# A change to a kernel

A Trainium2 kernel in Tile. Each change is traced through the code before it is run; then its result is given, and at the end why.

## The inputs

The reference program's inputs, by name, type and shape:

~~~text
x: float32 [6250, 256]
src: int32 [200000]
dst: int32 [200000]
L0_gnn_W: float32 [256, 256]
L0_gnn_b: float32 [256]
L0_mix_Wqkv: float32 [768, 256]
L0_mix_ln1_g: float32 [256]
L0_mix_ln1_b: float32 [256]
L0_mix_W1: float32 [256, 256]
L0_mix_b1: float32 [256]
L0_mix_W2: float32 [256, 256]
L0_mix_b2: float32 [256]
L0_mix_ln2_g: float32 [256]
L0_mix_ln2_b: float32 [256]
L0_ffn_gate_w: float32 [256, 8]
L0_ffn_gate_b: float32 [8]
L0_ffn_w1: float32 [8, 256, 1024]
L0_ffn_b1: float32 [8, 1024]
L0_ffn_w2: float32 [8, 1024, 256]
L0_ffn_b2: float32 [8, 256]
~~~

## The kernel

This version passes the check below. Parts that the changes do not touch are left out, as marked.

~~~python
from contextlib import ExitStack
import concourse.bass as bass
import concourse.tile as tile
from concourse import mybir
from concourse._compat import with_exitstack
F32 = mybir.dt.float32
BF16 = mybir.dt.bfloat16
I32 = mybir.dt.int32
U16 = mybir.dt.uint16
AF = mybir.ActivationFunctionType
OP = mybir.AluOpType
AX = mybir.AxisListType
PSUM = bass.MemoryType.PSUM
DRAM = bass.MemoryType.DRAM
P = 128
N_NODES = 6250
N_EDGES = 200000
D = 256
NB = 49
TAIL = N_NODES - (NB - 1) * P
NT = (N_EDGES + P - 1) // P
LAST = N_EDGES - (NT - 1) * P
NC = (NT + P - 1) // P
SE = 64
LP, LR = 125, 25
LN = 8
SN, ST = 112, 7
SW = 384
TRASH = 6400
AGR = TRASH + P
ND = (NB + 1) // 2
NDC = ND // 5
GN = 6
NG = 22
HID = NB * GN // 2
NGB = NB // 2
EB = 34
NGT = NGB * EB
NGC = (NGT + P - 1) // P
GB = 11
LAG = 8
SIDE = 0.56
NX = 6
FIRST = 1.2
ROW = 2 * D + 2
N_EXP = 8
DFF = 1024
CAP = 977
SLOTS = N_EXP * CAP
NCT = (CAP + P - 1) // P
EPS = 1e-5
FAR = 1.0e6
@with_exitstack
def graph_block_kernel(
    ctx: ExitStack,
    tc: tile.TileContext,
    x, src, dst, gnn_w, gnn_b, wqkv_t, ln1_g, ln1_b, w1_t, b1_c, w2_t, b2, ln2_g, ln2_b,
    gate_w, gate_b, fw1, fb1_c, fw2, fb2, out,
):
    nc = tc.nc
    V = nc.vector
    def rows(t):
        return P if t < NB - 1 else TAIL
    def node_rows(ap, t0, n):
        r = rows(t0)
        return ap[t0 * P:t0 * P + n * r, :].rearrange("(t p) d -> p t d", p=r)
    fours = [(t, 4) for t in range(0, NB - 1, 4)] + [(NB - 1, 1)]
    twos = [(t, 2) for t in range(0, NB - 1, 2)] + [(NB - 1, 1)]
    const = ctx.enter_context(tc.tile_pool(name="const", bufs=1))
    keep = ctx.enter_context(tc.tile_pool(name="keep", bufs=1))
    dram = ctx.enter_context(tc.tile_pool(name="dram", bufs=1, space=DRAM))
    def iota(pool, shape, name, pattern, base=0, mult=0, dtype=F32):
        o = pool.tile(shape, dtype, name=name)
        nc.gpsimd.iota(o, pattern=pattern, base=base, channel_multiplier=mult,
                       allow_small_or_imprecise_dtypes=True)
        return o
    g_dram = dram.tile([N_NODES, 3 * D], BF16, name="g_dram")
    agg = dram.tile([AGR, D], F32, name="agg")
    deg_dram = dram.tile([AGR, 1], F32, name="deg_dram")
    q_dram = dram.tile([len(twos), P, 2, 2 * P], F32, name="q_dram")
    xbuf = dram.tile([SLOTS, ROW], F32, name="xbuf")
    main = ExitStack()
    lists = main.enter_context(tc.tile_pool(name="lists", bufs=1))
    idx = lists.tile([P, NGC * P], I32, name="idx")
    rel = lists.tile([P, NGC * P], F32, name="rel")
    hiT = lists.tile([P, NDC, 2, 5 * NG], F32, name="hiT")
    loT = lists.tile([P, NDC, 2, 5 * NG], F32, name="loT")
    big = main.enter_context(tc.tile_pool(name="big", bufs=1))
    xs3 = big.tile([P, NB, 3 * D], BF16, name="xs3")
    xv = xs3.bitcast(F32)
    wpool = main.enter_context(tc.tile_pool(name="wts", bufs=1))
    mx = main.enter_context(tc.tile_pool(name="mx", bufs=1))
    mps = main.enter_context(tc.tile_pool(name="mmps", bufs=3, space=PSUM))
    early = ExitStack()
    raw = early.enter_context(tc.tile_pool(name="raw", bufs=1, side="right"))
    rwx = ExitStack()
    rw = rwx.enter_context(tc.tile_pool(name="raww", bufs=2, side="right"))
    rps = early.enter_context(tc.tile_pool(name="rawps", bufs=1, space=PSUM))
    kps = early.enter_context(tc.tile_pool(name="kvps", bufs=1, space=PSUM))
    LE = LR * SE
    dl = raw.tile([LP, LE], I32, name="dl")
    for p0, p1 in ((0, 32), (32, 64), (64, 96), (96, LP)):
        nc.sync.dma_start(dl[p0:p1], dst[p0 * LE:p1 * LE].rearrange("(p e) -> p e", e=LE))
    V.memset(xv[:, NB - 1, :], 0.0)
    def load_w(ap, o, name, pool=wpool):
        w = pool.tile([P, 2, o], F32, name=name)
        nc.sync.dma_start(w, ap.rearrange("(c p) o -> p c o", p=P))
        return w
    def load_x(t0, n):
        nc.sync.dma_start(xv[:rows(t0), t0:t0 + n, :D], node_rows(x, t0, n))
# ... lines 111 to 115 left out
    nx = raw.tile([LP, 1], I32, name="nx")
# ... lines 117 to 120 left out
    ident = const.tile([P, P], F32, name="ident")
    V.tensor_scalar(ident, jp, 0.0, None, op0=OP.is_equal)
    identb = const.tile([P, P], BF16, name="identb")
    V.tensor_copy(identb, ident)
    upto = const.tile([P, P], F32, name="upto")
    V.tensor_scalar(upto, jp, 0.0, None, op0=OP.is_ge)
    ones = const.tile([P, P], F32, name="ones")
    V.memset(ones, 1.0)
    pid = iota(const, [P, NB], "pid", [[P, NB]], mult=1)
    valid = const.tile([P, NB], F32, name="valid")
    V.tensor_scalar(valid, pid, float(N_NODES) - 0.5, None, op0=OP.is_lt)
    iota8 = iota(const, [P, N_EXP], "iota8", [[1, N_EXP]])
    iota8p = const.tile([P, N_EXP], F32, name="iota8p")
# ... lines 134 to 137 left out
    blank = raw.tile([P, nz, 2], F32, name="blank")
    V.memset(blank[:, :, 0:1], 0.0)
    V.memset(blank[:, :, 1:2].bitcast(I32), int(FAR))
    zeros = raw.tile([P, D], F32, name="zeros")
    V.memset(zeros, 0.0)
    mv = keep.tile([P, NB, 2], F32, name="mv")
    rstd = keep.tile([P, NB], F32, name="rstd")
    nmr = keep.tile([P, NB], F32, name="nmr")
    dinv = keep.tile([P, NB], F32, name="dinv")
    kvb = keep.tile([P, 2, 132], F32, name="kvb")
    base = keep.tile([P, N_EXP], F32, name="base")
    V.memset(base, 0.0)
    mstat = keep.tile([P, 6, 2], F32, name="mstat")
    V.memset(mstat, 1.0)
    def rsqrt(pool, o, v, add, name, bufs=1):
        r, w = v.shape
        def t(k):
            return pool.tile([P, w], F32, name=f"rs_{k}{name}", tag=f"rs_{k}{name}", bufs=bufs)[:r]
        h, s, y = t("h"), t("s"), t("y")
        V.tensor_scalar(h, v, add, -0.5, op0=OP.add, op1=OP.mult)
        V.tensor_scalar(y.bitcast(I32), h.bitcast(I32), -0.5, float(0x5F3759DF - 2 ** 22 - 2 ** 30),
                        op0=OP.mult, op1=OP.add)
        for k in range(3):
            V.tensor_mul(s, y, y)
            V.tensor_mul(s, s, h)
            V.scalar_tensor_tensor(o if k == 2 else y, s, 1.5, y, op0=OP.add, op1=OP.mult)
    def bank():
        return mps.tile([P, 512], F32, name="mm", tag="mm")
    def pair(tag, bufs, name):
        return mx.tile([P, 2, D], F32, name=name, tag=tag, bufs=bufs)
    def turn(s, r, n):
        tp = bank().rearrange("p (c m) -> p c m", c=2)
        for c in range(2):
            for i in range(n):
                nc.tensor.transpose(tp[:, c, i * r:(i + 1) * r], s[:r, i, c * P:(c + 1) * P], ident[:r, :r])
        return tp
    oneb = raw.tile([P, 1], BF16, name="oneb")
    V.memset(oneb, 1.0)
    nodef = iota(raw, [P, LN, ST], "nodef", [[1, LN], [LN * SN, ST]], mult=LN)
    negn = raw.tile([P, LN, ST], F32, name="negn")
# ... lines 178 to 180 left out
    p16 = raw.tile([P, 1], F32, name="p16")
# ... lines 182 to 185 left out
    grp2 = raw.tile([P, ST], F32, name="grp2")
    V.tensor_scalar(grp2, grp, 0.0, None, op0=OP.is_ge)
    V.scalar_tensor_tensor(grp, grp, 15.5, grp2, op0=OP.is_lt, op1=OP.mult)
    nxt = raw.tile([P, P], F32, name="nxt")
    V.tensor_scalar(nxt, jp, -1.0, None, op0=OP.is_equal)
    wrap = raw.tile([P, P], F32, name="wrap")
    V.tensor_scalar(wrap, jp, float(P - 1), None, op0=OP.is_equal)
    sel0 = raw.tile([P, P], F32, name="sel0")
# ... lines 194 to 197 left out
    nth = raw.tile([P, NGC], F32, name="nth")
    V.tensor_reduce(nth, past, AX.X, OP.add)
    rid = iota(raw, [P, NGC], "rid", [[P, NGC]], mult=1)
    goff = raw.tile([P, NGC], F32, name="goff")
    V.scalar_tensor_tensor(goff, nth, -float(EB), rid, op0=OP.mult, op1=OP.add)
    V.tensor_scalar(goff, goff, float(EB), float(P), op0=OP.add, op1=OP.mult)
    nfirst = raw.tile([P, NGC], F32, name="nfirst")
    V.tensor_scalar(nfirst, nth, 2.0 * P, -float(P), op0=OP.mult, op1=OP.add)
    gov = raw.tile([P, NGC], F32, name="gov")
# ... lines 207 to 209 left out
    selg = raw.tile([P, NG], F32, name="selg")
    V.tensor_scalar(selg, pg, pid[:, 0:1], None, op0=OP.is_equal)
    sel5 = raw.tile([P, 5, 5, NG], F32, name="sel5")
# ... lines 213 to 215 left out
    W = 5 * NG
    size = raw.tile([P, 1], F32, name="size")
    V.tensor_scalar(size, pid[:, 0:1], float(GN * (NG - 2)) - 0.5, -2.0, op0=OP.is_gt, op1=OP.mult)
    V.tensor_scalar(size, size, float(GN), None, op0=OP.add)
    hmask = raw.tile([P, 4, 32], F32, name="hmask")
    nc.gpsimd.iota(hmask, pattern=[[-32, 4], [0, 32]], base=0, channel_multiplier=1,
                   allow_small_or_imprecise_dtypes=True)
    hm2 = raw.tile([P, 4, 32], F32, name="hm2")
# ... lines 224 to 226 left out
    for i in range(2):
        va = raw.tile([P, 2, 129], F32, name=f"va{i}")
# ... lines 229 to 231 left out
    odd = raw.tile([P, 6], F32, name="odd")
    V.memset(odd, 0.0)
    def spread(ap, pool, name, n=D):
        w = pool.tile([P, n], F32, name=name)
        nc.sync.dma_start(w, bass.AP(tensor=ap.tensor, offset=ap.offset, ap=[[0, P], [1, n]]))
        return w
    def columns(ap, name):
        w = wpool.tile([P, 2], F32, name=name)
        nc.sync.dma_start(w, ap.rearrange("(c p) -> p c", p=P))
        return w
# ... lines 242 to 245 left out
    b1_s = wpool.tile([P, 2], F32, name="b1_s")
# ... lines 247 to 256 left out
    kv_ps = kps.tile([P, 2, 132], F32, name="kv_ps")
    cr_ps = rps.tile([P, 512], F32, name="cr_ps")
    sm_ps = rps.tile([P, 512], F32, name="sm_ps")
    one_by_one = (dst.rearrange("(n o) -> n o", o=1), src.rearrange("(n o) -> n o", o=1))
    begin = raw.tile([P, NB + 1], F32, name="begin")
    V.memset(begin[:, NB:], float(N_EDGES))
    normed_to = [0]
    def x_stats(t1):
        while normed_to[0] < t1:
            next(stats)
            yield
    def by_eights():
        for t0 in range(0, NB, 8):
            t1 = min(NB, t0 + 8)
            for t in range(t0, t1):
                r = rows(t)
                six = rw.tile([P, 6], F32, name="six", tag="six", bufs=4)
# ... lines 274 to 281 left out
    def four(name):
        t = mx.tile([P, 2 * ROW], F32, name=name, tag="slot", bufs=3)
        return t[:, :4 * D].rearrange("p (t d) -> p t d", d=D)
    def in_parts(t0, n, xs):
        r = rows(t0)
        part = [xs3[:r, t0:t0 + n, c * D:(c + 1) * D] for c in range(3)]
        nc.scalar.copy(part[0], xs[:r, :n, :])
        yield
        rest = four("rest")
        V.tensor_tensor(rest[:r, :n, :], xs[:r, :n, :], part[0], op=OP.subtract)
        yield
        nc.scalar.copy(part[1], rest[:r, :n, :])
        yield
        V.tensor_tensor(part[2], rest[:r, :n, :], part[1], op=OP.subtract)
    def row_weights():
        w = raw.tile([P, NB], F32, name="w", tag="w")
        V.tensor_mul(w, rstd, dinv)
        nb = raw.tile([P, NB], F32, name="nb", tag="nb")
        V.scalar_tensor_tensor(nb, mv[:, :, 0], -1.0, w, op0=OP.mult, op1=OP.mult)
        return w, nb
# ... lines 302 to 320 left out
    def all_of(g):
        for _ in g:
            pass
    found = {}
    def search():
        lastf = raw.tile([LP, LR], F32, name="lastf")
        V.tensor_copy(lastf, dl[:, SE - 1::SE])
        for g in range(LR):
            lt = rw.tile([LP, SN * ST], BF16, name="lt", tag="lt", bufs=2)
            V.tensor_scalar(lt, reps[:LP], lastf[:, g:g + 1], None, op0=OP.is_gt)
            for k in range(ST):
                nc.tensor.matmul(cr_ps[:SN, k:k + 1], lt[:, k * SN:(k + 1) * SN], oneb[:LP],
                                 start=(g == 0 and k == 0), stop=(g == LR - 1 and k == ST - 1))
            if g % 3 == 2:
                yield
        at0 = raw.tile([SN, ST], F32, name="at0")
        V.tensor_scalar(at0, cr_ps[:SN, :ST], float(SE), float(N_EDGES - SW), op0=OP.mult, op1=OP.min)
        at0i = raw.tile([SN, ST], I32, name="at0i")
        V.tensor_copy(at0i, at0)
        ers = []
        def window(k):
            er = rw.tile([SN, SW], I32, name="er", tag="er", bufs=4)
            nc.gpsimd.indirect_dma_start(
                out=er, out_offset=None, in_=one_by_one[0],
                in_offset=bass.IndirectOffsetOnAxis(ap=at0i[:, k:k + 1], axis=0))
            ers.append(er)
# ... lines 347 to 349 left out
        cnt = raw.tile([SN, LN, ST], F32, name="cnt")
        for k in range(0, ST, 2):
            for i in range(LN):
                jr = rw.tile([SN, SW], BF16, name="jr", tag="jr", bufs=1)
                V.tensor_scalar(jr, ers[k], nodef[:SN, i, k:k + 1], None, op0=OP.is_lt, op1=OP.add,
                                accum_out=cnt[:, i, k:k + 1])
                if k + 1 < ST:
                    ja = rw.tile([SN, SW], BF16, name="ja", tag="ja", bufs=1)
# ... lines 358 to 365 left out
        full = found["full"] = raw.tile([SN, ST], F32, name="full")
# ... lines 367 to 369 left out
        mask = raw.tile([SN, LN * ST, ST], F32, name="mask")
# ... lines 371 to 373 left out
        for i in range(LN):
            pick = rw.tile([P, P], F32, name="pick", tag="pick")
# ... lines 376 to 384 left out
        deg = raw.tile([P, NB], F32, name="deg")
# ... lines 386 to 388 left out
    def edge_lists():
        fb_ps = sm_ps[:, 64:64 + NGB]
        nc.tensor.matmul(fb_ps, sel0, begin[:, 1:2 * NGB:2], start=True, stop=True)
        fb = raw.tile([P, NGB], F32, name="fb")
        V.tensor_copy(fb, fb_ps)
        fd = raw.tile([P, NGB], F32, name="fd")
# ... lines 395 to 397 left out
        gst = raw.tile([P, NGC], F32, name="gst")
# ... lines 399 to 401 left out
        gsi = raw.tile([P, NGC], I32, name="gsi")
        V.tensor_scalar(gsi, gst, float(N_EDGES - P), None, op0=OP.min)
        picked = []
        for k, (v, w) in enumerate(((begin, NDC), (pid, NDC), (size, 1))):
# ... lines 406 to 409 left out
            t = raw.tile([P, w], F32, name=f"picked{k}")
# ... lines 411 to 413 left out
        ei = raw.tile([P, NDC], I32, name="ei")
        V.tensor_scalar(ei[:W], first[:W], float(N_EDGES - 2 * P), None, op0=OP.min)
        yield
        def gathered(c):
            return [rw.tile([P, P], I32, name=o, tag=o) for o in ("gd", "gs")]
        def fetch(tiles, r, at):
            for w, a in zip(tiles, one_by_one):
                nc.gpsimd.indirect_dma_start(out=w[:r], out_offset=None, in_=a,
                                             in_offset=bass.IndirectOffsetOnAxis(ap=at, axis=0))
        got = {}
        def ask(c):
            if c < NGC:
                got[c] = [rw.tile([P, P], I32, name=o, tag=o) for o in ("gd", "gs")]
                fetch(got[c], P, gsi[:, c:c + 1])
            elif c < NGC + NDC:
                d = c - NGC
                got[c] = [rw.tile([P, 2 * P], I32, name=o, tag=o) for o in ("wd", "ws")]
                fetch(got[c], W, ei[:W, d:d + 1])
        vend = found["vend"] = raw.tile([P, NDC], F32, name="vend")
# ... lines 433 to 437 left out
        for c in range(NGC):
            if c % 4 == 0:
                et = [rps.tile([P, 512], F32, name="et_ps", tag="et_ps", bufs=2) for _ in range(2)]
# ... lines 441 to 453 left out
        for c in range(NDC):
            wd, ws = got.pop(NGC + c)
            hs = rw.tile([P, 2 * P], I32, name="hs", tag="hs")
            kf = wd.bitcast(F32)
            V.tensor_scalar(kf[:W], wd[:W], node0[:W, c:c + 1], None, op0=OP.subtract)
            vl = rw.tile([P, 2 * P], F32, name="vl", tag="vl", bufs=1)
# ... lines 460 to 472 left out
            for v, o in ((kf, hiT), (lf, loT)):
                et_ps = rps.tile([P, 512], F32, name="et_ps", tag="et_ps", bufs=2)
# ... lines 475 to 480 left out
    def checked():
        hl = LE // 2
        for i, w in ((0, hl), (1, hl - 1)):
            sh = rw.tile([LP, hl], BF16, name="sh", tag="sh", bufs=1)
# ... lines 485 to 492 left out
        wide = raw.tile([1, NGB], F32, name="wide")
# ... lines 494 to 497 left out
    def first_chain():
# ... lines 499 to 502 left out
        live = True
        for f in fours:
            for _ in graph_rows(*f, w, nb, False):
                yield
                if live:
                    live = next(lists, "end") != "end"
        if live:
            yield from lists
        yield from checked()
    def blanks(t, n):
        r = min(P, SLOTS - t * P)
        slots = xbuf[t * P:t * P + n * r, :].rearrange("(t p) d -> p t d", p=r)
        for c in range(2):
            nc.sync.dma_start(slots[:, :, c * D:(c + 1) * D], zeros[:r].unsqueeze(1).to_broadcast([r, n, D]))
        nc.sync.dma_start(slots[:, :, 2 * D:], blank[:r, :n, :])
    def first_passes():
        NGR = len(twos)
        xts, xnts = {}, {}
        late = []
        def load(gi):
            if NX <= gi < NGR:
                t0, n = twos[gi]
                xts[gi] = pair("X", 4, "xt")
                nc.sync.dma_start(xts[gi][:rows(t0), :n, :], node_rows(x, t0, n))
        def normed(gi):
            t0, n = twos[gi]
            r = rows(t0)
            all_of(x_stats(t0 + n))
            xn = pair("S", 3, "xn")
            for i in range(n):
                v = xts[gi][:r, i, :] if gi >= NX else xv[:r, t0 + i, :D]
                nc.scalar.activation(xn[:r, i, :], v, AF.Identity,
                                     bias=nmr[:r, t0 + i:t0 + i + 1], scale=rstd[:r, t0 + i:t0 + i + 1])
            return xn
        def turned(gi, xn):
            t0, n = twos[gi]
            tp = turn(xn, rows(t0), n)
            xnts[gi] = pair("B", 4, "xnt")
            nc.scalar.copy(xnts[gi][:, :, :n * rows(t0)], tp[:, :, :n * rows(t0)])
        def outer(t, r, ek, va):
            for g in range(2):
                nc.tensor.matmul(kv_ps[:, g, :129], ek[:r, g * P:(g + 1) * P], va[:r, g, :],
                                 start=(t == 0 and g == 0), stop=(t == NB - 1 and g == 1))
        turned(0, normed(0))
        yield
        for gi in range(NGR):
# ... lines 549 to 568 left out
            for i in range(n):
# ... lines 570 to 573 left out
                ek = rw.tile([P, D], F32, name="ek", tag="ek", bufs=1)
                nc.scalar.activation(ek[:r], kp[:r, :D], AF.Exp)
                rk = rw.tile([P, D], F32, name="rk", tag="rk", bufs=1)
# ... lines 577 to 580 left out
                V.scalar_tensor_tensor(ek[:r], ek[:r], 1.0, rk[:r], op0=OP.min, op1=OP.add)
                if i == 0 and xn is not None:
                    turned(gi + 1, xn)
                late.append((t0 + i, r, ek, va))
                yield
                if i == 0 and n > 1:
                    outer(*late.pop())
            z0, z1 = (nz * k // (NGR - 1) for k in (gi, gi + 1))
# ... lines 589 to 591 left out
    with tc.manual_schedule():
        all_of(x_stats(8))
        V.tensor_add(lb_s, lb_s, b2_s)
        F, C = first_passes(), first_chain()
        f = c = 0
        live = [True, True]
        while any(live):
            if live[1]:
                live[1] = next(C, "end") != "end"
                c += 1
            while live[0] and (f < FIRST * c or not live[1]):
                live[0] = next(F, "end") != "end"
                f += 1
        for g in range(2):
# ... lines 606 to 609 left out
        bad = raw.tile([1, 1], F32, name="bad")
        V.tensor_reduce(bad, odd_ps[:1], AX.X, OP.add)
        badi = raw.tile([1, 1], I32, name="badi")
# ... lines 613 to 615 left out
    with tc.If(flag == 1):
        with tc.tile_pool(name="gp", bufs=1, side="right") as gp:
            def gbank(name, w=P):
                return rps.tile([P, 512], F32, name=name, tag="et_ps", bufs=2)[:, :w]
            di = gp.tile([P, NC, P], I32, name="di")
            si = gp.tile([P, NC, P], I32, name="si")
            nc.gpsimd.iota(di[:, NC - 1, :], pattern=[[1, P]], base=TRASH, channel_multiplier=0)
            V.memset(si[:, NC - 1, :], 0)
            for d, ap in ((di, dst), (si, src)):
                end = (NC - 1) * P * P
                nc.sync.dma_start(d[:, :NC - 1, :], ap[:end].rearrange("(c p e) -> p c e", p=P, e=P))
                w = (N_EDGES - end) // P
                nc.sync.dma_start(d[:w, NC - 1, :], ap[end:end + w * P].rearrange("(p e) -> p e", e=P))
                nc.sync.dma_start(d[w:w + 1, NC - 1, :LAST], ap[end + w * P:].rearrange("(p e) -> p e", p=1))
            nc.sync.dma_start(agg[N_NODES:N_NODES + 2 * P, :].rearrange("(t p) d -> p t d", p=P),
                              zeros.unsqueeze(1).to_broadcast([P, 2, D]))
            nc.sync.dma_start(agg[N_NODES + 2 * P:AGR, :], zeros[:AGR - N_NODES - 2 * P, :])
            trash = gp.tile([P, 1], F32, name="trash")
            V.tensor_scalar(trash, pid[:, 0:1], float(TRASH), None, op0=OP.add)
            dc = gp.tile([P, P], F32, name="dc")
            sc = gp.tile([P, P], I32, name="sc")
            def turned(c):
                for s, o in ((di, dc), (si, sc)):
                    cf = gp.tile([P, P], F32, name="cf", tag="dg")
                    V.tensor_copy(cf, s[:, c, :])
                    ct_ps = gbank("ct_ps")
                    nc.tensor.transpose(ct_ps, cf, ident)
                    V.tensor_copy(o, ct_ps)
            def merged(i):
                cur = gp.tile([P, 1], F32, name="cur", tag="cur")
                V.tensor_copy(cur, dc[:, bass.ds(i, 1)])
                dg = gp.tile([P, P], F32, name="dg", tag="dg")
# ... lines 648 to 650 left out
                eq = gp.tile([P, P], F32, name="eq", tag="eq")
                V.tensor_scalar(eq, rp_, cur, None, op0=OP.is_equal)
                fore = gp.tile([P, P], F32, name="fore", tag="fore")
                V.scalar_tensor_tensor(fore, jp, 0.0, eq, op0=OP.is_lt, op1=OP.mult)
                rep = gp.tile([P, 1], F32, name="rep", tag="rep")
                V.tensor_reduce(rep, fore, AX.X, OP.add)
                V.tensor_scalar(rep, rep, 0.0, None, op0=OP.is_equal)
                to = gp.tile([P, 1], F32, name="to", tag="to")
                V.tensor_scalar(to, cur, trash, rep, op0=OP.subtract, op1=OP.mult)
                V.tensor_scalar(to, to, trash, None, op0=OP.add)
                toi = gp.tile([P, 1], I32, name="toi", tag="toi")
# ... lines 662 to 664 left out
            for c in range(NC):
                turned(c)
                with tc.For_i(0, P, 1) as i:
                    eq, toi = merged(i)
                    ct = gp.tile([P, 1], F32, name="ct", tag="ct")
# ... lines 670 to 673 left out
            dg2 = gp.tile([P, AGR // P], F32, name="dg2")
# ... lines 675 to 679 left out
            for c in range(NC):
                turned(c)
                with tc.For_i(0, P, 1) as i:
                    eq, toi = merged(i)
                    gi = gp.tile([P, 1], I32, name="gi", tag="gi")
                    V.tensor_copy(gi, sc[:, bass.ds(i, 1)])
                    g3 = gp.tile([P, 3 * D], BF16, name="g3", tag="g3")
# ... lines 687 to 689 left out
                    eb = gp.tile([P, P], BF16, name="eb", tag="eb")
# ... lines 691 to 694 left out
                    sm = gp.tile([P, D], F32, name="smg", tag="smg")
# ... lines 696 to 707 left out
    with tc.tile_pool(name="ga", bufs=GB, side="right") as ga, \
            tc.tile_pool(name="de", bufs=2, side="right") as de, \
            tc.tile_pool(name="gaps", bufs=2, space=PSUM) as gps, \
            tc.tile_pool(name="deps", bufs=1, space=PSUM) as dps, \
            tc.tile_pool(name="bups", bufs=2, space=PSUM) as bps, \
            tc.manual_schedule():
        sums = {}
        there = set()
        scatters = []
        def put_sum(t, ps):
            gi = t // 2
            if gi not in sums:
                sums[gi] = pair("G", 3, "ag")
            nc.scalar.copy(sums[gi][:, t % 2, :], ps)
            there.add(t)
        def onehots(u, p):
            c, b = divmod(u, 5)
            o = []
            for g in (2 * p, 2 * p + 1):
                for h in range(2):
                    col = b * NG + g
                    lo = de.tile([P, P], BF16, name="lo", tag="lo", bufs=8)
                    V.tensor_scalar(lo, rowb, loT[:, c, h, col:col + 1], None, op0=OP.is_equal)
                    hi = de.tile([P, NB * GN], BF16, name="hi", tag="hi", bufs=8)
                    V.tensor_scalar(hi, hib, hiT[:, c, h, col:col + 1], None, op0=OP.is_equal)
                    o.append((lo, hi))
            return o
        def dense():
# ... lines 736 to 738 left out
            for u in range(ND + 1):
                for p in range(half):
                    if u >= 1 and p >= 1:
                        A = mats[u - 1]
                        if p == 1:
                            acc_ps = dps.tile([P, D], F32, name="ps_d", tag="ps_d")
                        for hi in range((p - 1) * NB // (half - 1), p * NB // (half - 1)):
                            for h in range(3):
                                nc.tensor.matmul(acc_ps, A[:, hi, :], xs3[:, hi, h * D:(h + 1) * D],
                                                 start=(hi == 0 and h == 0), stop=(hi == NB - 1 and h == 2))
                    coming = None
                    if u < ND:
                        if p == 0:
                            mats[u] = de.tile([P, NB, P], BF16, name="A", tag="A")
                        coming = (u, p, onehots(u, p))
                    if made is not None:
                        uu, pp, oh = made
                        for i in range(2):
                            g = 2 * pp + i
                            w = GN if g < NG - 2 else 4
                            at = GN * g if g < NG - 1 else P - 4
                            bp = bps.tile([P, 512], F32, name="bp", tag="bp")
                            for h in range(2):
                                lo, hi = oh[2 * i + h]
                                nc.tensor.matmul(bp[:, :NB * GN], lo, hi, start=(h == 0), stop=(h == 1))
                            nc.scalar.copy(mats[uu][:, :, at:at + w],
                                           bp[:, :NB * GN].rearrange("p (s k) -> p s k", k=GN)[:, :, :w])
                        if pp == half - 1:
                            V.tensor_tensor(mats[uu][:, 2 * uu, :], mats[uu][:, 2 * uu, :], identb, op=OP.add)
                    made = coming
                    if u >= 1 and p == half - 1:
                        put_sum(2 * (u - 1), acc_ps)
                    yield
        def gather():
            tiles = {}
            ps = None
            for j in range(NGT + LAG):
                if j < NGT:
                    gt = ga.tile([P, 3 * D], BF16, name="gt", tag="gt")
                    nc.gpsimd.indirect_dma_start(
                        out=gt, out_offset=None, in_=g_dram,
                        in_offset=bass.IndirectOffsetOnAxis(ap=idx[:, j:j + 1], axis=0))
                    oh = ga.tile([P, P], BF16, name="oh", tag="oh")
                    V.tensor_scalar(oh, rowb, rel[:, j:j + 1], None, op0=OP.is_equal)
                    tiles[j] = (gt, oh)
                i = j - LAG
                if i >= 0:
                    k, e = divmod(i, EB)
                    t = 2 * k + 1
                    if e == 0:
                        ps = gps.tile([P, D], F32, name="ps", tag="ps")
                        for h in range(3):
                            nc.tensor.matmul(ps, identb, xs3[:, t, h * D:(h + 1) * D], start=(h == 0), stop=False)
                    gt, oh = tiles.pop(i)
                    for h in range(3):
                        nc.tensor.matmul(ps, oh, gt[:, h * D:(h + 1) * D], start=False,
                                         stop=(e == EB - 1 and h == 2))
                    if e == EB - 1:
                        put_sum(t, ps)
                yield
        def small(shape, name, bufs=2, dtype=F32):
            return mx.tile(shape, dtype, name=name, tag=name, bufs=bufs)
        def routing(batch, lgt, slots):
            tiles = [(gi, i) for gi in batch for i in range(twos[gi][1])]
            m = len(tiles)
            t0 = twos[batch[0]][0]
            fullm = [P, m, N_EXP]
            def per_token(ap):
                return ap.unsqueeze(2).to_broadcast(fullm)
            def a3(name):
                return small([P, 4, N_EXP], name)[:, :m, :]
            def a2(name):
                return small([P, 4], name)[:, :m]
            lg = lgt[:, :m, :]
            red = a2("red")
            V.tensor_reduce(red, lg, AX.X, OP.max)
            pr = a3("pr")
            V.tensor_tensor(pr, lg, per_token(red), op=OP.subtract)
            nc.scalar.activation(pr, pr, AF.Exp)
            yield
            V.tensor_reduce(red, pr, AX.X, OP.add)
            V.reciprocal(red, red)
            V.tensor_tensor(pr, pr, per_token(red), op=OP.mult)
            top = a2("top")
            V.tensor_reduce(top, pr, AX.X, OP.max)
            V.tensor_tensor(pr, pr, per_token(top), op=OP.is_equal)
            V.scalar_tensor_tensor(pr, pr, -float(N_EXP), iota8p.unsqueeze(1).to_broadcast(fullm),
                                   op0=OP.mult, op1=OP.add)
            ei = a2("ei")
            V.tensor_reduce(ei, pr, AX.X, OP.min)
            oh = a3("ohr")
            V.tensor_tensor(oh, iota8.unsqueeze(1).to_broadcast(fullm), per_token(ei), op=OP.is_equal)
            V.tensor_tensor(oh, oh, per_token(valid[:, t0:t0 + m]), op=OP.mult)
            fore = small([P, 5, N_EXP], "fore")
            V.memset(fore[:, 0, :], 0.0)
            for b in range(m):
                V.tensor_add(fore[:, b + 1, :], fore[:, b, :], oh[:, b, :])
            yield
            pp = bank()
            nc.tensor.matmul(pp[:, :(m + 1) * N_EXP], ones, fore[:, :m + 1, :].rearrange("p t e -> p (t e)"),
                             start=True, stop=False)
            nc.tensor.matmul(pp[:, :m * N_EXP], upto, oh.rearrange("p t e -> p (t e)"), start=False, stop=True)
            yield
            run = a3("run")
            V.tensor_tensor(run, pp[:, :m * N_EXP].rearrange("p (t e) -> p t e", e=N_EXP),
                            base.unsqueeze(1).to_broadcast(fullm), op=OP.add)
            V.tensor_tensor(base, base, pp[:, m * N_EXP:(m + 1) * N_EXP], op=OP.add)
            V.tensor_mul(run, run, oh)
            pos = a2("pos")
            V.tensor_reduce(pos, run, AX.X, OP.add)
            kept = a2("kept")
            V.tensor_scalar(kept, pos, float(CAP), None, op0=OP.is_le)
            b = 0
            for gi in batch:
                n = twos[gi][1]
                V.tensor_tensor(slots[gi][:, :n, 2 * D], top[:, b:b + n], kept[:, b:b + n], op=OP.mult)
                b += n
            V.tensor_scalar(ei, ei, float(CAP), FAR - 1.0, op0=OP.mult, op1=OP.add)
            V.tensor_add(pos, pos, ei)
            put = small([P, 4], "put", dtype=I32)
            V.scalar_tensor_tensor(put[:, :m], kept, -FAR, pos, op0=OP.mult, op1=OP.add)
            for b, (gi, i) in enumerate(tiles):
                r = rows(twos[gi][0])
                ins = nc.gpsimd.indirect_dma_start(
                    out=xbuf, out_offset=bass.IndirectOffsetOnAxis(ap=put[:r, b:b + 1], axis=0),
                    in_=slots[gi][:r, i, :], in_offset=None, bounds_check=SLOTS - 1, oob_is_err=False)
                tc.declare_no_dep(ins.ins, group="tokens", reason="each token has a slot of its own")
                tc.add_to_no_dep_group("tokens", ins.ins)
                yield
        def rounds():
            NGR = len(twos)
            xts, qs, ss, slots = {}, {}, {}, {}
            lgt = None
            def load(gi):
                if gi < NGR:
                    t0, n = twos[gi]
                    r = rows(t0)
                    xts[gi] = pair("X", 4, "xt")
                    nc.sync.dma_start(xts[gi][:r, :n, :], node_rows(x, t0, n))
                    qs[gi] = pair("Q", 2, "q")
                    nc.sync.dma_start(qs[gi][:, :, :n * r], q_dram[gi, :, :, :n * r])
            def of(gi):
                t0, n = twos[gi]
                return t0, n, rows(t0)
            def stats(s, r, n, at):
                for i in range(n):
                    six = small([P, 6], "six")
                    V.bn_stats(six[:r], s[:r, i, :])
                    V.bn_aggr(mstat[:r, at + i, :], six[:r])
            load(0)
            yield
            for k in range(-2, NGR):
                a = k + 2 if k + 2 < NGR else None
                b = k + 1 if 0 <= k + 1 < NGR else None
                c = k if k >= 0 else None
                while c is not None and any(twos[c][0] + i not in there for i in range(twos[c][1])):
                    yield
                if a is not None:
                    load(a + 1)
                    at0, an, ar = of(a)
                    s = ss[a] = pair("S", 3, "s")
                    for i in range(an):
                        nc.scalar.activation(s[:ar, i, :], xts[a][:ar, i, :], AF.Identity,
                                             bias=nmr[:ar, at0 + i:at0 + i + 1], scale=rstd[:ar, at0 + i:at0 + i + 1])
                if c is not None:
                    ct0, cn, cr = of(c)
                    ag = sums.pop(c)
                    tp = turn(ag, cr, cn)
                    agt = pair("B", 4, "agt")
                    nc.scalar.copy(agt[:, :, :cn * cr], tp[:, :, :cn * cr])
                yield
                def attend(i):
                    q = qs[a]
                    ap_ = bank()[:, :264].rearrange("p (g w) -> p g w", g=2)
                    for g in range(2):
                        nc.tensor.matmul(ap_[:ar, g, :], q[:, g, i * ar:(i + 1) * ar], kvb[:, g, :],
                                         start=True, stop=True)
                    return ap_
                def attended(i, ap_):
                    z = small([P, 2, 4], "z")
                    V.tensor_scalar(z[:ar], ap_[:ar, :, 128:132], 1e-6, None, op0=OP.add)
                    V.reciprocal(z[:ar], z[:ar])
                    u = small([P, D], "u", bufs=1)
                    V.tensor_tensor(
                        u[:ar].rearrange("p (g h m) -> p g h m", g=2, h=4),
                        ap_[:ar, :, 0:128].rearrange("p g (h m) -> p g h m", h=4),
                        z[:ar].unsqueeze(3).to_broadcast([ar, 2, 4, 32]), op=OP.mult)
                    V.tensor_add(ss[a][:ar, i, :], ss[a][:ar, i, :], u[:ar])
                if a is not None:
                    ap0 = attend(0)
                yield
                if c is not None:
                    hp = bank().rearrange("p (c m) -> p c m", c=2)
                    for i in range(cn):
                        for h in range(2):
                            nc.tensor.matmul(hp[:cr, i, :], agt[:, h, i * cr:i * cr + cr], gnn_w_s[:, h, :],
                                             start=(h == 0), stop=(h == 1))
                if a is not None:
                    attended(0, ap0)
                    if an > 1:
                        ap1 = attend(1)
                yield
                if a is not None and an > 1:
                    attended(1, ap1)
                if c is not None:
                    slot = slots[c] = mx.tile([P, 2, ROW], F32, name="slot", tag="slot", bufs=3)
                    V.tensor_copy(slot[:, :cn, 2 * D + 1].bitcast(I32), pid[:, ct0:ct0 + cn])
                    for i in range(cn):
                        V.scalar_tensor_tensor(ag[:cr, i, :], hp[:cr, i, :], dinv[:cr, ct0 + i:ct0 + i + 1],
                                               gnn_b_s[:cr], op0=OP.mult, op1=OP.add)
                yield
                if a is not None:
                    stats(ss[a], ar, an, 0)
                yield
                if c is not None:
                    V.scalar_tensor_tensor(slot[:cr, :cn, D:2 * D], ag[:cr, :cn, :], 0.0, xts.pop(c)[:cr, :cn, :],
                                           op0=OP.max, op1=OP.add)
                    nc.sync.dma_start(node_rows(out, ct0, cn), slot[:cr, :cn, D:2 * D])
                    stats(slot[:, :, D:2 * D], cr, cn, 4)
                yield
                rs = small([P, 6], "rs")
                nb = small([P, 6], "nb")
                rsqrt(mx, rs, mstat[:, :, 1], EPS, "r", bufs=1)
                V.scalar_tensor_tensor(nb, mstat[:, :, 0], -1.0, rs, op0=OP.mult, op1=OP.mult)
                yield
                def norm(o, s, r, n, at):
                    for i in range(n):
                        nc.scalar.activation(o[:r, i, :], s[:r, i, :], AF.Identity, bias=nb[:r, at + i:at + i + 1],
                                             scale=rs[:r, at + i:at + i + 1])
                if a is not None:
                    norm(ss[a], ss[a], ar, an, 0)
                if c is not None:
                    norm(slot[:, :, :D], slot[:, :, D:2 * D], cr, cn, 4)
                yield
                if a is not None:
                    nn = an * ar
                    tp = turn(ss[a], ar, an)
                    x1t = pair("B", 4, "x1t")
                    for h in range(2):
                        nc.scalar.activation(x1t[:, h, :nn], tp[:, h, :nn], AF.Identity, bias=be1_c[:, h:h + 1],
                                             scale=g1_c[:, h:h + 1])
                    V.tensor_mul(s[:ar, :an, :], s[:ar, :an, :],
                                 ln1_g_s[:ar].unsqueeze(1).to_broadcast([ar, an, D]))
                if b is not None:
                    bt0, bn, br = of(b)
                    norm(ss[b], ss[b], br, bn, 2)
                yield
                if c is not None:
                    tp = turn(slot[:, :, :D], cr, cn)
                    xmt = pair("B", 4, "xmt")
                    nc.scalar.copy(xmt[:, :, :cn * cr], tp[:, :, :cn * cr])
                if a is not None:
                    V.tensor_add(s[:ar, :an, :], s[:ar, :an, :], lb_s[:ar].unsqueeze(1).to_broadcast([ar, an, D]))
                yield
                if a is not None:
                    hp = bank().rearrange("p (c m) -> p c m", c=2)
                    for g in range(2):
                        for h in range(2):
                            nc.tensor.matmul(hp[:, g, :nn], w1_s[:, h, g * P:(g + 1) * P], x1t[:, h, :nn],
                                             start=(h == 0), stop=(h == 1))
                    ht = pair("B", 4, "ht")
                    for g in range(2):
                        nc.scalar.activation(ht[:, g, :nn], hp[:, g, :nn], AF.Gelu, bias=b1_s[:, g:g + 1])
                if b is not None:
                    V.tensor_mul(ss[b][:br, :bn, :], ss[b][:br, :bn, :],
                                 ln2_g_s[:br].unsqueeze(1).to_broadcast([br, bn, D]))
                yield
                if c is not None:
                    lp = bank()
                    for i in range(cn):
                        for h in range(2):
                            nc.tensor.matmul(lp[:cr, i * N_EXP:(i + 1) * N_EXP], xmt[:, h, i * cr:i * cr + cr],
                                             gate_s[:, h, :], start=(h == 0), stop=(h == 1))
                    if lgt is None:
                        lgt, batch = small([P, 4, N_EXP], "lgt"), []
                        if cr < P:
                            V.memset(lgt, 0.0)
                    at = 2 * len(batch)
                    batch.append(c)
                if b is not None:
                    V.tensor_add(xts[b][:br, :bn, :], xts[b][:br, :bn, :],
                                 ln2_b_s[:br].unsqueeze(1).to_broadcast([br, bn, D]))
                    V.tensor_add(xts[b][:br, :bn, :], xts[b][:br, :bn, :], ss.pop(b)[:br, :bn, :])
                yield
                if c is not None:
                    V.tensor_tensor(lgt[:cr, at:at + cn, :], lp[:cr, :cn * N_EXP].rearrange("p (t e) -> p t e", e=N_EXP),
                                    gate_b_s[:cr].unsqueeze(1).to_broadcast([cr, cn, N_EXP]), op=OP.add)
                if a is not None:
                    yp = bank().rearrange("p (c m) -> p c m", c=2)
                    for i in range(an):
                        for g in range(2):
                            nc.tensor.matmul(yp[:ar, i, :], ht[:, g, i * ar:i * ar + ar], w2_s[:, g, :],
                                             start=(g == 0), stop=(g == 1))
                yield
                if a is not None:
                    V.tensor_add(s[:ar, :an, :], yp[:ar, :an, :], s[:ar, :an, :])
                    stats(s, ar, an, 2)
                yield
                if c is not None and (len(batch) == 2 or c == NGR - 1):
                    yield from routing(batch, lgt, slots)
                    lgt = None
        G, Dn, S = gather(), dense(), rounds()
        n_dense = (ND + 1) * (NG // 2)
        done_d = done_s = 0
        alive = {"g": True, "d": True, "s": True}
        def step(name, gen):
            if alive[name]:
                try:
                    next(gen)
                except StopIteration:
                    alive[name] = False
        j = 0
        while any(alive.values()):
            step("g", G)
            while alive["d"] and done_d * (NGT + LAG) < n_dense * (j + 1):
                step("d", Dn)
                done_d += 1
            while alive["s"] and done_s < SIDE * (j + 1):
                step("s", S)
                done_s += 1
            j += 1
    main.close()
    with tc.tile_pool(name="fw", bufs=2) as fw, tc.tile_pool(name="fc", bufs=1) as fc, \
            tc.tile_pool(name="fps", bufs=2, space=PSUM) as fps:
        fb1_s = fc.tile([P, N_EXP * 8], F32, name="fb1_s")
        nc.scalar.dma_start(fb1_s, fb1_c)
        fb2_s = fc.tile([P, N_EXP, D], F32, name="fb2_s")
        nc.scalar.dma_start(fb2_s.rearrange("p e d -> p (e d)"),
                            bass.AP(tensor=fb2.tensor, offset=fb2.offset, ap=[[0, P], [1, N_EXP * D]]))
        last = CAP - (NCT - 1) * P
        for e in range(N_EXP):
            w1e = fw.tile([P, 2, DFF], F32, name="w1e", tag="w1e")
            nc.sync.dma_start(w1e, fw1[e].rearrange("(c p) f -> p c f", p=P))
            w2e = fw.tile([P, DFF // P, D], F32, name="w2e", tag="w2e")
            nc.sync.dma_start(w2e, fw2[e].rearrange("(c p) d -> p c d", p=P))
            xe = fw.tile([P, NCT, ROW], F32, name="xe", tag="xe")
            r0 = e * CAP
            for i0, i1 in ((0, 4), (4, NCT - 1)):
                nc.sync.dma_start(xe[:, i0:i1, :],
                                  xbuf[r0 + i0 * P:r0 + i1 * P, :].rearrange("(t p) d -> p t d", p=P))
            nc.sync.dma_start(xe[:last, NCT - 1, :], xbuf[r0 + (NCT - 1) * P:r0 + CAP, :])
            who = fw.tile([P, NCT], I32, name="who", tag="who")
            for i0, i1, r in ((0, 4, P), (4, NCT - 1, P), (NCT - 1, NCT, last)):
                V.tensor_copy(who[:r, i0:i1], xe[:r, i0:i1, 2 * D + 1].bitcast(I32))
            for i0 in range(0, NCT, 4):
                tiles = [(i, P if i < NCT - 1 else last) for i in range(i0, i0 + 4)]
                nn = sum(r for _, r in tiles)
                xet = fw.tile([P, 2, 512], F32, name="xet", tag="xet")
                for c in range(2):
                    tp = fps.tile([P, 512], F32, name="tpf", tag="tpf")
                    for i, r in tiles:
                        nc.tensor.transpose(tp[:, (i - i0) * P:(i - i0) * P + r],
                                            xe[:r, i, c * P:(c + 1) * P], ident[:r, :r])
                    nc.scalar.copy(xet[:, c, :nn], tp[:, :nn])
                hm = fw.tile([P, DFF // P, 512], F32, name="hm", tag="hm")
                for f in range(DFF // P):
                    hp = fps.tile([P, 512], F32, name="hpf", tag="hpf", bufs=3)
                    for c in range(2):
                        nc.tensor.matmul(hp[:, :nn], w1e[:, c, f * P:(f + 1) * P], xet[:, c, :nn],
                                         start=(c == 0), stop=(c == 1))
                    nc.scalar.activation(hm[:, f, :nn], hp[:, :nn], AF.Relu,
                                         bias=fb1_s[:, e * 8 + f:e * 8 + f + 1])
                for j in range(0, 4, 2):
                    pair = tiles[j:j + 2]
                    y = fw.tile([P, 2, D], F32, name="y", tag="y")
                    for k, (i, r) in enumerate(pair):
                        yp = fps.tile([P, D], F32, name="ypf", tag="ypf")
                        for f in range(DFF // P):
                            nc.tensor.matmul(yp[:r, :], hm[:, f, (i - i0) * P:(i - i0) * P + r], w2e[:, f, :],
                                             start=(f == 0), stop=(f == DFF // P - 1))
                        V.tensor_add(y[:r, k, :], yp[:r, :], fb2_s[:r, e, :])
                        nc.scalar.activation(y[:r, k, :], y[:r, k, :], AF.Copy, scale=xe[:r, i, 2 * D:2 * D + 1])
                    parts = [(slice(0, 2), P)] if pair[1][1] == P else [(slice(0, 1), P), (slice(1, 2), last)]
                    fin = fw.tile([P, 2, D], I32, name="fin", tag="fin")
                    rep = fw.tile([P, 2, D], F32, name="rep", tag="rep")
                    neg = fw.tile([P, 2, D], F32, name="neg", tag="neg")
                    for k, r in parts:
                        V.tensor_scalar(fin[:r, k], y[:r, k], 0.0, 0.0, op0=OP.mult, op1=OP.is_equal)
                        V.tensor_scalar(rep[:r, k], y[:r, k], 0.0, 1.0e4, op0=OP.is_gt, op1=OP.mult)
                        V.tensor_scalar(neg[:r, k], y[:r, k], 0.0, -1.0e4, op0=OP.is_lt, op1=OP.mult)
                        V.tensor_add(rep[:r, k], rep[:r, k], neg[:r, k])
                        V.copy_predicated(rep[:r, k], fin[:r, k], y[:r, k])
                        i = pair[0][0] + k.start
                        V.tensor_add(rep[:r, k], rep[:r, k], xe[:r, i:i + k.stop - k.start, D:2 * D])
                    for k, (i, r) in enumerate(pair):
                        ins = nc.gpsimd.indirect_dma_start(
                            out=out, out_offset=bass.IndirectOffsetOnAxis(ap=who[:r, i:i + 1], axis=0),
# ... lines 1126 to 1128 left out
_INS = ["x", "src", "dst", "gnn_w", "gnn_b", "wqkv_t", "ln1_g", "ln1_b", "w1_t", "b1_c", "w2_t", "b2",
        "ln2_g", "ln2_b", "gate_w", "gate_b", "fw1", "fb1_c", "fw2", "fb2"]
def kernel(**inputs):
# ... lines 1132 to 1135 left out
    def given(name):
        return _np.asarray(inputs[name])
# ... lines 1138 to 1151 left out
    for name in _INS:
        a = _np.ascontiguousarray(arrays[name])
        sent[f"in_{name}"] = a
        args.append(nc.dram_tensor(f"in_{name}", a.shape, mybir.dt.from_np(a.dtype), kind="ExternalInput").ap())
    args.append(nc.dram_tensor("out_0", (N_NODES, D), F32, kind="ExternalOutput").ap())
# ... lines 1157 to 1161 left out
~~~

## The check

Each version is built for the chip and then run in the instruction-level simulator with its race detector on. The run must end, and the outputs must be finite and agree with the reference within bounds. A version can fail by a data race, a semaphore race, a deadlock, NaN or inf, wrong values, a read of memory that it has not written, or a refusal by the build. The simulator fills memory that was never written with NaN and refuses most reads of bytes that still belong to an earlier tile. Tile gives a tile its slot at its first write; tiles of one tag take their slots in the order in which the code first writes them, while other ready work may be reordered; a deadlock over slots is found when the kernel is built. The race detector takes semaphore waits and drains, with what follows from them, as order. Queue order serves between TensorE's matmuls and transposes, except in the row-tile case below; on another engine it does not order a compute instruction's write after an earlier compute instruction's read, whatever the distance. It also counts as data races, when nothing orders them, two engines on one PSUM bank and 32-partition quadrant, reads included; two matmuls from different row tiles of one tiling mode into one bank and quadrant; and two Pool instructions in which different Q7 cores both read or both write the same 16 partitions, the cores being counted from each operand's start partition. A wait on an engine's compute instruction covers its earlier compute instructions. Most reads of SBUF or PSUM bytes last written under another tensor's name are refused, padding included.

## Change 1, to the kernel above

~~~diff
--- before.py
+++ after.py
@@ -814,7 +814,9 @@
             V.tensor_reduce(red, lg, AX.X, OP.max)
             pr = a3("pr")
             V.tensor_tensor(pr, lg, per_token(red), op=OP.subtract)
+            yield
             nc.scalar.activation(pr, pr, AF.Exp)
+            yield
             yield
             V.tensor_reduce(red, pr, AX.X, OP.add)
             V.reciprocal(red, red)
@@ -833,6 +835,7 @@
             V.memset(fore[:, 0, :], 0.0)
             for b in range(m):
                 V.tensor_add(fore[:, b + 1, :], fore[:, b, :], oh[:, b, :])
+            yield
             yield
             pp = bank()
             nc.tensor.matmul(pp[:, :(m + 1) * N_EXP], ones, fore[:, :m + 1, :].rearrange("p t e -> p (t e)"),
@@ -893,6 +896,7 @@
                 c = k if k >= 0 else None
                 while c is not None and any(twos[c][0] + i not in there for i in range(twos[c][1])):
                     yield
+                yield
                 if a is not None:
                     load(a + 1)
                     at0, an, ar = of(a)
@@ -961,6 +965,7 @@
                 rsqrt(mx, rs, mstat[:, :, 1], EPS, "r", bufs=1)
                 V.scalar_tensor_tensor(nb, mstat[:, :, 0], -1.0, rs, op0=OP.mult, op1=OP.mult)
                 yield
+                yield
                 def norm(o, s, r, n, at):
                     for i in range(n):
                         nc.scalar.activation(o[:r, i, :], s[:r, i, :], AF.Identity, bias=nb[:r, at + i:at + i + 1],
@@ -969,6 +974,7 @@
                     norm(ss[a], ss[a], ar, an, 0)
                 if c is not None:
                     norm(slot[:, :, :D], slot[:, :, D:2 * D], cr, cn, 4)
+                yield
                 yield
                 if a is not None:
                     nn = an * ar
@@ -1055,6 +1061,7 @@
                 done_d += 1
             while alive["s"] and done_s < SIDE * (j + 1):
                 step("s", S)
+                if not alive['s'] and not sums.get('pr'): print('S end',j,done_s); sums['pr']=1
                 done_s += 1
             j += 1
     main.close()
~~~

### Trace

1. Hunks in order.
 - `routing`: one `yield` before the `Exp` activation on `pr`, and a second one after it.
 - `routing`: a second `yield` after the `fore` additions, before `pp = bank()`.
 - `rounds`: one `yield` after the `while c is not None` wait, before `load(a + 1)` and `turn(ag, cr, cn)`.
 - `rounds`: a second `yield` after `rsqrt`/`nb`.
 - `rounds`: a second `yield` after the two `norm` calls.
 - Driver: a `print` when S ends, plus `sums['pr']=1`.
 No operand, shape, tag or bank changes. Only the emission order against `gather` and `dense` moves.

2. Is the print harmful? `sums` is keyed by integers; `put_sum` tests `gi`, and `sums.pop(c)` takes integers. The key `'pr'` meets none of them, and the line emits no instruction. Closed.

3. Do the yields inside `routing` let S itself interleave wrongly? `rounds` uses `yield from routing(batch, lgt, slots)`, so the next round starts only after routing ends. `pr`, `fore`, `pp` and `base` keep their order within S, and `gather`/`dense` touch none of them. The mm banks inside this block come from `bank()` calls in S alone. Closed for S's own tags.

4. What does S share with the others? Tag G: `sums[gi] = pair("G", 3, "ag")`, first written by `nc.scalar.copy(sums[gi][:, t % 2, :], ps)` from `gather` or `dense`. S releases it late: `turn(ag...)`, then the write `V.scalar_tensor_tensor(ag[:cr, i, :], hp...`, then the last read in `V.scalar_tensor_tensor(slot[:cr, :cn, D:2 * D], ag...`. So at most three groups can be live in emission order. Does S still keep pace?

5. Steps per round. Before: 14 yields, plus routing every second round with 3 + 4 = 7, so 17.5 on average. After: 17, plus 6 + 4 = 10 every second round, so 22. The driver gives S 0.56 step per j, hence 39.3 j per round instead of 31.25. `NGT + LAG` = 816 + 8 = 824. `n_dense` = 26 * 11 = 286, so a dense round takes 11 * 824 / 286 = 31.69 j. A gather group takes 34 j. The passing kernel keeps pace at 31.25; the changed one loses over 5 j per round.

6. First trips. Step 0 is `load(0)`; rounds k=-2 and -1 take 17 steps each, so round 0 passes its `while` at step 35, needing 0.56(j+1) > 35: j=62. Group 0 has t=1 at j=41 and t=0 at dense index 11+10=21, where j+1 > 60.5, j=60. No stall. Round 1 starts at step 52, j=92; its dense sum is index 32, also j=92, and the driver steps D before S. From there S never waits: even round c starts at step 35 + 22c, odd c at 30 + 22c.

7. Last read of `ag` is six steps after the start: start yield, turn, ap0, hp, ag write, stats, slot read. Compare it with the first write of group c+3.
 - c=10: step 261, j=466. Group 13: dense index 11*14+10=164, j+1 > 472.5, j=472. Safe.
 - c=11: step 278, j=496. Group 14: index 175, j=504. Safe.
 - c=12: step 305, j+1 > 544.6, j=544. Group 15: index 186, j+1 > 535.9, j=535; its gather half comes at 34*15+33+8=551. The write comes first.

8. State at j=535 when D issues `put_sum(30, acc_ps)`. Before this D step S has run through step 299 (0.56 * 535 = 299.6), which for round 12 (start 35+264=299) is exactly the new yield after the `while`. The turn of group 12 is not emitted. Groups 12, 13 and 14 have been written and hold all three G slots.

9. Can the copy simply wait? It is a ScalarE copy needing the slot of group 12. That slot frees after the VectorE read at step 305, which needs `hp`, which needs `agt`, which is `nc.scalar.copy(agt...)` at step 300, later in the same ScalarE stream. The Trainium skill's PSUM page calls the ScalarE queue strict FIFO. So with the code order kept, as `tc.manual_schedule()` indicates, the copy waits for work behind itself. Reordering ready ScalarE work past it would be the only way out; nothing printed in this block provides it.

10. Could a further buffer absorb it? Only `bufs=3` is passed for G, and `put_sum` has no back-pressure. The last trip would be worse: round 24 would start at step 563, j=1005, though its dense sum is emitted near j=821. No.

11. Weighing: data values, operands and shapes are untouched, so wrong values or NaN have no source. The slot cycle on tag G at group 15 follows from the printed pacing and is met first. The forecast is a deadlock, most likely found at build; the remaining doubt is whether the scheduler would lift the later ScalarE copy over the blocked one.

Verdict before the run: it deadlocks (chance of passing: 6 in 100).

### Result

The version deadlocked.

~~~text
DeadlockException: Deadlock detected!
Tile ag_17978 (needed by I-17979, InstTensorCopy from kernel.py::721) is waiting for a slot of tag 'G' of pool 'mx' (bufs=3); all of that tag's slots are held by ag_15512, ag_16344, ag_17178.
Tile gt_18153 (needed by I-18156, InstDMACopy from kernel.py::778) is waiting for a slot of tag 'gt' (without tag= or offset=, a tile's tag is its name) of pool 'ga' (bufs=11); all of that tag's slots are held by gt_17861, gt_17873, gt_17921, gt_17930, gt_17994, gt_18003, gt_18015, gt_18050, gt_18073, gt_18082, gt_18138.
If the tiles on a line above must be live at the same time, raise bufs= for their tag or give some of them another tag.
  line 1164, in kernel: with _tile.TileContext(nc) as tc:
~~~

## Trying a fix

Steps 8 and 9 found this. The blocked copy's ag_17978 fits group 15; holders ag_15512, ag_16344 and ag_17178 fit groups 12 to 14. The gt line, with 11 held, likely follows from it. `SIDE` must cover 22 steps per round: 0.56 * 22 / 17.5 = 0.704 at least.

~~~diff
--- before.py
+++ after.py
@@ -40,5 +40,5 @@
 GB = 11
 LAG = 8
-SIDE = 0.56
+SIDE = 0.72
 NX = 6
 FIRST = 1.2
~~~

At 0.72, two rounds of 44 steps take 61.1 j, against 63.4 for two dense sums and 68 for two gather groups. S then catches up and waits in its `while`; each last `ag` read comes about 9 j after a round starts, well before the copy of group c+3. All added yields stay. The new order could expose a race or another tag's limit, but the other slot tags in this block are not shared between generators, so that risk is small. Chance of passing: 92 in 100.

The patched version passed the check.

The patched version passed, which bears out the pacing cause; it was not run on a chip. The patch cures the fault: `rounds` keeps pace again, every added yield stays, and no check is loosened. It gives up only the lower ratio of 0.56. "0.704 at least" says too much: 0.704 restores 31.25 trips, but 22 / 31.69, about 0.694, already matches the dense sums, and no run found the limit.

## Why change 1 failed

With code order kept, the first write of a tile must not wait for a slot whose last uses depend on work behind that write in its own queue; emitting it after those uses rules this out. For tag `G` only the driver's pacing and `bufs=3` see to that: `put_sum` takes a slot whenever the first of a group's producers finishes, without asking whether `rounds` has freed one.

Before the change, 17.5 / 0.56 = 31.25 trips per round, below the dense 31.69 and the gather 34, kept three buffers enough.

On a chip. The build stops while the instructions are being ordered, so no program exists and nothing reaches a chip.

The trace in hindsight. Steps 5 to 9 decided it, and their numbers hold on a recount. Step 9 left open whether a later ScalarE copy could be lifted past the blocked one; the deadlock shows that it was not, and step 11's guess that the build would find it held. Steps 5 to 8 and 10, and the 63.4 of the try, take `half` in `dense` as 11. Its definition is among the left-out lines, but `n_dense = (ND + 1) * (NG // 2)` implies it. The `gt` wait was not forecast.

To carry over. When yields are added to a generator that a fixed ratio interleaves with its producers, recompute driver trips per round for each, then compare the emission of the oldest buffer's last use with the first write that reuses its slot.
